# A change to a kernel

A Trainium2 kernel in raw Bass. Each change is traced through the code before it is run; then its result is given, and at the end why.

## The inputs

The reference program's inputs, by name, type and shape:

~~~text
x: float32 [50000, 96]
src: int32 [50000]
dst: int32 [50000]
edge_attr_4: float32 [50000, 4]
L1_gnn_W_node: float32 [96, 96]
L1_gnn_b_node: float32 [96]
L1_gnn_g_node: float32 [96]
L1_gnn_beta_node: float32 [96]
L1_gnn_W_edge: float32 [4, 96]
L1_gnn_b_edge: float32 [96]
L1_gnn_g_edge: float32 [96]
L1_gnn_beta_edge: float32 [96]
L1_gnn_W_msg: float32 [288, 96]
L1_gnn_b_msg: float32 [96]
L1_gnn_g_msg: float32 [96]
L1_gnn_beta_msg: float32 [96]
~~~

## The kernel

This version passes the check below. Parts that the changes do not touch are left out, as marked.

~~~python
import concourse.bass as bass
from concourse import mybir
from contextlib import ExitStack
F32 = mybir.dt.float32
I32 = mybir.dt.int32
ALU = mybir.AluOpType
ACT = mybir.ActivationFunctionType
AXX = mybir.AxisListType.X
P = 128
N = 50000
E = 50000
C = 96
ED = 4
EPS = 1e-5
W = 4
NODE_GROUPS = 98
NWIN = W * NODE_GROUPS
NPAD = NWIN * P
FULL_WIN = N // P
REST = N - FULL_WIN * P
T = 8
EDGE_GROUPS = 50
EPAD = EDGE_GROUPS * T * P
PAD_DST = NPAD
DUMP = NPAD + 1
TABLE_ROWS = NPAD + 1 + P
R = 15
ROW_GROUPS = FULL_WIN // R
CHUNK = E // (2 * EDGE_GROUPS)
NCHUNK = 2 * EDGE_GROUPS
SLOTS = 2
WP_E = 96
ROW = C + 2
HI, LO = 13, 32
A1 = C + 1
NACC = 2
# ... lines 37 to 43 left out
def wait(engine, sem, value):
    if not (isinstance(value, int) and value <= 0):
        engine.wait_ge(sem, value)
def is_last(i, n):
    return isinstance(i, int) and i == n - 1
def program(nc, x, src_g, dst_g, dst_row, dst_line, ea_t, ea_g, valid, w_node, b_node, g_node, beta_node, w_edge, b_edge,
            g_edge, beta_edge, w_msg, b_msg, g_msg, beta_msg, out):
    h1_tab = nc.dram_tensor("h1_tab", [N, C], F32, kind="Internal").ap()
    p_tab = nc.dram_tensor("p_tab", [NPAD, C], F32, kind="Internal").ap()
    q_tab = nc.dram_tensor("q_tab", [NPAD + 1, C], F32, kind="Internal").ap()
    sums = [nc.dram_tensor(f"sums{a}", [TABLE_ROWS, A1], F32, kind="Internal").ap() for a in range(NACC)]
    edge_rows = nc.dram_tensor("edge_rows", [EPAD, ROW], F32, kind="Internal").ap()
    src_p = nc.dram_tensor("src_p", [P, EDGE_GROUPS * T], I32, kind="Internal").ap()
    dst_q = nc.dram_tensor("dst_q", [P, EDGE_GROUPS * T], I32, kind="Internal").ap()
    msgs = [nc.dram_tensor(f"msgs{a}", [TABLE_ROWS, C], F32, kind="Internal").ap() for a in range(NACC)]
    whole = ExitStack()
    with whole:
        def keep(name, shape, dt=F32):
            return whole.enter_context(nc.sbuf_tensor(name, shape, dt))
        x1 = keep("x1", [P, NWIN * C])
        ident = keep("ident", [P, P])
        ones = keep("ones", [P, P])
        earlier = keep("earlier", [P, P])
        eps = keep("eps", [P, 1])
        dump_row = keep("dump_row", [P, 1])
        w_cat = keep("w_cat", [A1, 3 * C])
# ... lines 70 to 74 left out
        rows4 = keep("rows4", [P, 4 * C])
        kept = keep("kept", [P, NODE_GROUPS, 3 * W])
        grams = keep("grams", [C, 2, A1])
        starts = keep("starts", [1, 416], I32)
        flag = keep("flag", [1, 1], I32)
        line = keep("line", [P, P])
        v = Shared()
        v.edge_rows, v.src_p, v.dst_q, v.dst_line = edge_rows, src_p, dst_q, dst_line
        v.starts, v.flag, v.line, v.ea_g = starts, flag, line, ea_g
        v.x, v.src_g, v.dst_g, v.dst_row = x, src_g, dst_g, dst_row
        v.ea_t, v.valid, v.w_node, v.b_node = ea_t, valid, w_node, b_node
        v.g_node, v.beta_node, v.w_edge, v.b_edge = g_node, beta_node, w_edge, b_edge
        v.g_edge, v.beta_edge, v.w_msg, v.b_msg = g_edge, beta_edge, w_msg, b_msg
        v.g_msg, v.beta_msg, v.out, v.h1_tab = g_msg, beta_msg, out, h1_tab
        v.p_tab, v.q_tab, v.sums, v.msgs = p_tab, q_tab, sums, msgs
        v.x1, v.ident, v.ones, v.earlier = x1, ident, ones, earlier
        v.eps, v.dump_row, v.w_cat, v.w_ef = eps, dump_row, w_cat, w_ef
        v.w_e, v.be, v.ge, v.bte = w_e, be, ge, bte
        v.gn, v.btn, v.gm, v.btm = gn, btn, gm, btm
# ... lines 94 to 101 stand in the diff
    edges(nc, v, second=True)
    norm_rows_phase(nc, v)
    nodes(nc, v, last=True)
def setup_phase(nc, v):
    H = 2
    STEPS = ROW_GROUPS // H
    span = R * C
    main = FULL_WIN * P
    with ExitStack() as st:
        def sb(name, shape, dt=F32):
            return st.enter_context(nc.sbuf_tensor(name, shape, dt))
        def sem(name):
# ... lines 114 to 120 stand in the diff
        ids, consts = sem("ids"), sem("consts")
        weights, weights2 = sem("weights"), sem("weights2")
        x_in = [sem(f"x_in{u}") for u in range(H)]
        h_out = [sem(f"h_out{u}") for u in range(H)]
# ... lines 125 to 131 stand in the diff
        steps = STEPS
        with nc.Block() as block:
            @block.sync
            def _(sp):
                for dst, s in ((v.w_cat[0:C, 0:C], v.w_msg[0:C, :]), (v.w_cat[0:C, C:2 * C], v.w_msg[C:2 * C, :]),
                               (v.w_cat[0:C, 2 * C:], v.w_node[:, :]), (v.w_ef[:, :], v.w_msg[2 * C:3 * C, :]),
                               (v.w_e[:, :], v.w_edge[:, :]), (v.w_cat[C:A1, 2 * C:], v.b_node.rearrange("(a n) -> a n", a=1)),
                               (v.be, v.b_edge.rearrange("(n a) -> n a", a=1)), (v.ge, v.g_edge.rearrange("(n a) -> n a", a=1)),
                               (v.bte, v.beta_edge.rearrange("(n a) -> n a", a=1)), (v.gn, v.g_node.rearrange("(n a) -> n a", a=1)),
# ... lines 141 to 143 left out
                    sp.dma_start(dst, s).then_inc(weights, 16)
                def step(i):
                    for u in range(H):
                        g = H * i + u
                        wait(sp, x_free, g - H + 1)
                        sp.dma_start(xin[:, u, :], xv[:, bass.ds(g * span, span)]).then_inc(x_in[u], 16)
                loop(sp, steps, step)
                sp.wait_ge(x_free, ROW_GROUPS)
                sp.dma_start(xin[0:REST, 0, 0:C], v.x[main:N, :]).then_inc(rest_in, 16)
            @block.gpsimd
            def _(pool):
                pool.memset(v.ident[:, :], 0.0).then_inc(ids, 1)
# ... lines 156 to 185 stand in the diff
                    last = dve.bn_stats(bn[0:rows, u, r, :], xi[0:rows, r * C:(r + 1) * C])
                last.then_inc(chain, 1)
                m = [mom[0:rows, k, 0:nrow] for k in range(8)]
                me, se, mo, so = (bn[0:rows, u, 0:nrow, k] for k in (1, 2, 4, 5))
                wait(dve, chain, 5 * g + 1)
                dve.tensor_tensor(m[0], me, mo, ALU.add)
                dve.tensor_tensor(m[1], me, mo, ALU.subtract)
                dve.tensor_tensor(m[2], se, so, ALU.add).then_inc(chain, 1)
                wait(dve, chain, 5 * g + 2)
                dve.scalar_tensor_tensor(m[3], m[1], 0.25, m[1], ALU.mult, ALU.mult).then_inc(chain, 1)
                wait(dve, chain, 5 * g + 3)
                dve.scalar_tensor_tensor(m[4], m[2], 1.0 / C, m[3], ALU.mult, ALU.add).then_inc(var_ready, 1)
                wait(dve, std_ready, g + 1)
                dve.reciprocal(m[6], m[5]).then_inc(chain, 1)
                wait(dve, chain, 5 * g + 4)
                dve.scalar_tensor_tensor(m[7], m[0], -0.5, m[6], ALU.mult, ALU.mult).then_inc(chain, 1)
                wait(dve, chain, 5 * g + 5)
                wait(dve, h_out[u], 16 * stores)
                for r in range(nrow):
                    last = dve.tensor_scalar(xo[0:rows, r * C:(r + 1) * C], xi[0:rows, r * C:(r + 1) * C],
                                             m[6][:, r:r + 1], m[7][:, r:r + 1], ALU.mult, ALU.add)
                last.then_inc(x_free, 1)
            @block.vector
            def _(dve):
                dve.memset(v.w_cat[C:A1, 0:C], 0.0).then_inc(pads, 1)
                dve.memset(pad_row, -1e30).then_inc(pads, 1)
                def step(i):
                    for u in range(H):
                        norm(dve, P, R, xin[:, u, :], xout[:, u, :], u, H * i + u, x_in[u], 16 * (i + 1), i)
                loop(dve, steps, step)
                norm(dve, REST, 1, xin[:, 0, :], xout[:, 0, :], 0, ROW_GROUPS, rest_in, 16, STEPS)
            @block.scalar
            def _(act):
# ... lines 219 to 225 stand in the diff
                                   bias=v.eps[0:rows, :]).then_inc(std_ready, 1)
                def step(i):
                    for u in range(H):
                        g = H * i + u
                        root(P, R, g)
                        wait(act, x_free, g + 1)
                        act.activation(xout[:, u, :], xout[:, u, :], ACT.Relu).then_inc(h_ready, 1)
                        wait(act, h_ready, g + 1)
                        act.dma_start(hv[:, bass.ds(g * span, span)], xout[:, u, :]).then_inc(h_out[u], 16)
                loop(act, steps, step)
                root(REST, 1, ROW_GROUPS)
                act.wait_ge(x_free, ROW_GROUPS + 1)
                act.activation(xout[0:REST, 0, 0:C], xout[0:REST, 0, 0:C], ACT.Relu).then_inc(h_ready, 1)
                act.wait_ge(h_ready, ROW_GROUPS + 1)
                act.dma_start(v.h1_tab[main:N, :], xout[0:REST, 0, 0:C]).then_inc(rest_out, 16)
# ... lines 241 to 246 stand in the diff
        def sem(name):
            return st.enter_context(nc.semaphore(name + "p"))
        def part(dt, lo, n, rows=P):
            t = v.x1[0:rows, lo:lo + n]
            return t if dt == F32 else t.bitcast(dt)
        dg, sg, da, db = (part(I32, k * NT, NT) for k in range(4))
        hi, lo, t0, t1, t2, t3 = (part(I32, (4 + k) * NT, NT) for k in range(6))
        hif, lof, up = (part(F32, (10 + k) * NT, NT) for k in range(3))
# ... lines 255 to 257 left out
        base = 14 * NT + NT * (HI + LO) // 2
# ... lines 259 to 261 left out
        cnt, incl, one, sc = part(F32, o, 416, 1), part(F32, o + 416, 416, 1), part(F32, o + 832, 416, 1), part(F32, o + 1248, 8, 1)
# ... lines 263 to 265 left out
        loaded, chain, hot, crossed, moved, summed, stored = (sem(n) for n in ("loaded", "chain", "hot", "crossed", "moved", "summed", "stored"))
        with nc.Block() as block:
            @block.sync
            def _(sp):
                sp.dma_start(dg, v.dst_g).then_inc(loaded, 16)
                sp.dma_start(sg, v.src_g).then_inc(loaded, 16)
                sp.dma_start(da, v.dst_line[:, 0:EPAD].rearrange("a (p c) -> (a p) c", p=P)).then_inc(loaded, 16)
                sp.dma_start(db, v.dst_line[:, 1:EPAD + 1].rearrange("a (p c) -> (a p) c", p=P)).then_inc(loaded, 16)
                sp.wait_ge(crossed, 1)
                for k in range(T):
                    sp.dma_start(blocks[:, k * HI * LO:(k + 1) * HI * LO],
                                 cross[k * HI:(k + 1) * HI, k * LO:(k + 1) * LO]).then_inc(moved, 16)
                sp.wait_ge(stored, 32)
            @block.scalar
            def _(act):
                act.wait_ge(chain, 12)
                act.dma_start(v.src_p, t0).then_inc(stored, 16)
                act.dma_start(v.dst_q, t3).then_inc(stored, 16)
                act.wait_ge(stored, 32)
            @block.vector
            def _(dve):
# ... lines 287 to 328 left out
            def _(pe):
                pe.wait_ge(hot, 1)
                def step(i):
                    m = pe.matmul(ps[0:T * HI, 0:T * LO], oh_hi[:, bass.ds(i * T * HI, T * HI)],
                                  oh_lo[:, bass.ds(i * T * LO, T * LO)], start=isinstance(i, int) and i == 0,
                                  stop=is_last(i, EDGE_GROUPS), skip_group_check=True)
                    if is_last(i, EDGE_GROUPS):
                        m.then_inc(summed, 1)
                loop(pe, EDGE_GROUPS, step)
                pe.wait_ge(hot, 2)
                pe.matmul(ps1[0:1, 0:1], ups, v.ones[:, 0:1], start=True, stop=True).then_inc(summed, 1)
class EdgeStats:
    def __init__(self, nc, v, st, at):
        def sem(name):
            return st.enter_context(nc.semaphore(name + "e"))
# ... lines 344 to 399 left out
class Messages:
    def __init__(self, nc, v, st, got, gotq, msg, gathered, msg_free):
        def sb(name, shape):
            return st.enter_context(nc.sbuf_tensor(name + "m", shape, F32))
        def sem(name):
            return st.enter_context(nc.semaphore(name + "m"))
        def bank(name, n=1):
            return st.enter_context(nc.psum_tensor(name + "m", [P, n * 512], F32))
# ... lines 408 to 411 left out
        self.ps_ef, self.ps_msg, self.ps_gram = bank("ps_ef", self.HB), bank("ps_msg", self.HB), bank("ps_gram")
        self.ea_in, self.ef_mm, self.ef_relu, self.msg_mm, self.with_p, self.with_q, self.ready, self.gram_done, self.ones, self.out = (
            sem(n) for n in ("ea_in", "ef_mm", "ef_relu", "msg_mm", "with_p", "with_q", "ready", "gram_done", "ones", "out"))
# ... lines 415 to 433 left out
    def gram(self, pe, i, u, k):
        first = isinstance(i, int) and i == 0 and u == 0 and k == 0
        end = is_last(i, EDGE_GROUPS // 2) and u == 1 and k == T - 1
        m = pe.matmul(self.ps_gram[0:C, 0:A1], self.msg(u, k, 0, C), self.msg(u, k, 0, A1), start=first, stop=end,
                      skip_group_check=True)
        if k == T - 1:
            m.then_inc(self.gram_done, 1)
    def edge_relu(self, act, g):
        HB = self.HB
        for h in range(HB):
            wait(act, self.ef_mm, HB * g + h + 1)
            wait(act, self.msg_mm, HB * (g - 1) + h + 1)
            act.activation(self.ef[:, h * 512:h * 512 + 512], self.ps_ef[0:C, h * 512:h * 512 + 512], ACT.Relu,
                           bias=self.v.be).then_inc(self.ef_relu, 1)
# ... lines 448 to 457 left out
    def message_relu(self, act, g, u):
        for h in range(self.HB):
            wait(act, self.with_q, self.HB * g + h + 1)
            self.msg_free(act, g)
            act.activation(self.msg(u, slice(4 * h, 4 * h + 4), 0, C), self.got[:, u, 4 * h:4 * h + 4, 0:C],
                           ACT.Relu).then_inc(self.ready, 1)
    def finish_dve(self, dve):
        dve.wait_ge(self.gram_done, EDGE_GROUPS)
        dve.tensor_copy(self.v.grams[:, 1, :], self.ps_gram[0:C, 0:A1]).then_inc(self.out, 1)
        dve.wait_ge(self.out, 1)
def gather_phase(nc, v, second):
    H = 2
    STEPS = EDGE_GROUPS // H
    tag = "g2" if second else "g1"
    with ExitStack() as st:
        def sb(name, shape, dt=F32):
            return st.enter_context(nc.sbuf_tensor(name + tag, shape, dt))
        def sem(name):
            return st.enter_context(nc.semaphore(name + tag))
        idx = [sb("src", [P, H, T], I32), sb("row", [P, H, T], I32)]
        dst = sb("dst", [P, H, T], I32)
        got = sb("got", [P, H, T, C if second else ROW])
        gotq = sb("gotq", [P, H, T, C]) if second else None
        rows = sb("rows", [P, H, T, ROW]) if second else got
# ... lines 482 to 488 stand in the diff
        def msg(u, k, c0, c1):
            return rows[:, u, k, c0:c1]
        if second:
            m = Messages(nc, v, st, got, gotq, msg, gathered, lambda act, g: wait(act, m.gram_done, g - 1))
        else:
            es = EdgeStats(nc, v, st, 0)
        with nc.Block() as block:
# ... lines 496 to 518 stand in the diff
                def step(i):
                    loads(i, 1)
                    store(i, 0)
                    if not is_last(i, STEPS):
                        loads(i + 1, 0)
                    store(i, 1)
                loop(sp, STEPS, step)
                if not second:
                    es.finish_sp(sp)
                for u in range(H):
                    sp.wait_ge(stored[u], 16 * STEPS)
            @block.gpsimd
            def _(pool):
                def step(i):
                    for u in range(H):
                        wait(pool, idx_in[u], 16 * (NI + 1) * (i + 1))
                        if second:
                            wait(pool, m.ready, m.HB * (2 * i + u - 1))
                        else:
                            wait(pool, stored[u], 16 * i)
# ... lines 539 to 546 left out
            def _(dve):
                for u in range(H):
                    dve.memset(rows[:, u, :, C:A1], 1.0).then_inc(ready, 1)
                def step(i):
                    for u in range(H):
                        wait(dve, idx_in[u], 16 * (NI + 1) * (i + 1))
                        wait(dve, stored[u], 16 * i)
                        dve.tensor_copy(rows[:, u, :, A1], dst[:, u, :]).then_inc(dst_set, 1)
                        if second:
                            m.add_parts(dve, i, u)
                        else:
                            es.take(dve, i, u)
# ... lines 559 to 561 left out
            def _(pe):
                pe.wait_ge(ready, H)
                def step(i):
# ... lines 565 to 578 left out
            def _(act):
                act.wait_ge(ready, H)
                def step(i):
                    for u in range(H):
                        if second:
                            m.edge_relu(act, 2 * i + u)
                            wait(act, stored[u], 16 * i)
                            m.message_relu(act, 2 * i + u, u)
                        else:
                            es.relus(act, i, u)
                loop(act, STEPS, step)
                if not second:
                    es.finish_act(act)
def scatter_phase(nc, v, second):
    H = 2
    STEPS = EDGE_GROUPS // H
# ... lines 595 to 599 left out
        def sb(name, shape, dt=F32):
            return st.enter_context(nc.sbuf_tensor(name + tag, shape, dt))
        def sem(name):
            return st.enter_context(nc.semaphore(name + tag))
        def bank(name, n=1):
            return st.enter_context(nc.psum_tensor(name + tag, [P, n * 512], F32))
        src, dst, rows = (sb(n, [P, H, T], I32) for n in ("src", "dst", "rows"))
# ... lines 607 to 615 left out
            tot = sb("tot", [P, H, T, C])
# ... lines 617 to 631 left out
        totals, copied, turn, ready = (sem(n) for n in ("totals", "copied", "turn", "ready"))
# ... lines 633 to 688 left out
                def step(i):
                    gather(i, 1)
                    scatter(i, 0)
                    if not is_last(i, STEPS):
                        gather(i + 1, 0)
                    scatter(i, 1)
# ... lines 695 to 775 left out
                def step(i):
                    for u in range(H):
                        if second:
                            m.edge_relu(act, H * i + u)
                            m.message_relu(act, H * i + u, u)
                        else:
                            es.relus(act, i, u)
# ... lines 783 to 785 left out
def scattered_node_phase(nc, v, last):
    H = 2
    STEPS = NODE_GROUPS // H
# ... lines 789 to 791 left out
    WP = W * P
    with ExitStack() as st:
        def sb(name, shape, dt=F32):
            return st.enter_context(nc.sbuf_tensor(name + tag, shape, dt))
        def sem(name):
            return st.enter_context(nc.semaphore(name + tag))
        def bank(name, n=1):
            return st.enter_context(nc.psum_tensor(name + tag, [P, n * 512], F32))
        xs = sb("xs", [P, H, W, C])
        sa, sb_ = sb("sa", [P, H, W, width]), sb("sb", [P, H, W, width])
        xn = sb("xn", [P, H, W, C])
        ht = sb("ht", [A1, H, WP])
        ps_t, ps_o = bank("ps_t", H), bank("ps_o", H if last else W)
        mine = sb("mine", [P, H, 3 * W])
        y = sb("y", [P, H, W, C if last else A1])
        if last:
            fin = sb("fin", [P, H, W, C])
        else:
            pq = sb("pq", [P, H, W, 2 * C])
            bn, mom = sb("bn", [P, H, W, 6]), sb("mom", [P, H, 8, W])
# ... lines 812 to 817 left out
        stored = [sem(f"stored{u}") for u in range(H)]
        xw = v.x[0:FULL_WIN * P, :].rearrange("(w p) f -> p w f", p=P)
# ... lines 820 to 824 left out
        with nc.Block() as block:
# ... lines 826 to 946 left out
            def _(pe):
                if not last:
                    pe.wait_ge(ready, H)
                def step(i):
                    for u in range(H):
# ... lines 952 to 965 left out
                        else:
# ... lines 967 to 972 left out
                            for w in range(W):
                                first = isinstance(i, int) and i == 0 and u == 0 and w == 0
                                end = is_last(i, STEPS) and u == H - 1 and w == W - 1
                                m = pe.matmul(ps_gram[0:C, 0:A1], y[:, u, w, 0:C], y[:, u, w, :], start=first, stop=end,
                                              skip_group_check=True)
# ... lines 978 to 980 left out
            def _(act):
                def step(i):
                    for u in range(H):
# ... lines 984 to 991 left out
                        if last:
                            wait(act, fin_ready, g - 1)
                            act.activation(y[:, u, :, :], ps_o[:, u * 512:u * 512 + W * C].rearrange("p (w c) -> p w c", w=W),
                                           ACT.Relu).then_inc(y_ready, 1)
                            wait(act, fin_ready, g + 1)
                            if is_last(i, STEPS) and u == H - 1:
                                k = FULL_WIN - W * g
                                act.dma_start(v.out[W * g * P:FULL_WIN * P, :].rearrange("(w p) f -> p w f", p=P),
                                              fin[:, u, 0:k, :]).then_inc(stored[u], 16)
                                act.dma_start(v.out[FULL_WIN * P:N, :], fin[0:REST, u, k, :]).then_inc(stored[u], 16)
                            else:
                                act.dma_start(v.out[bass.ds(g * WP, WP), :].rearrange("(w p) f -> p w f", p=P),
                                              fin[:, u, :, :]).then_inc(stored[u], 16)
                        else:
                            o = ps_o[:, :].rearrange("p (w c) -> p w c", w=W)
                            wait(act, stored[u], 32 * i)
                            act.activation(pq[:, u, :, :], o[:, :, 0:2 * C], ACT.Copy).then_inc(pq_ready, 1)
                            wait(act, gram_done, g - 1)
                            act.activation(y[:, u, :, 0:C], o[:, :, 2 * C:3 * C], ACT.Relu).then_inc(y_ready, 1)
                            wait(act, pq_ready, g + 1)
                            for t, part in ((v.p_tab, pq[:, u, :, 0:C]), (v.q_tab, pq[:, u, :, C:2 * C])):
                                act.dma_start(t[bass.ds(g * WP, WP), :].rearrange("(p w) f -> p w f", w=W), part
                                              ).then_inc(stored[u], 16)
# ... lines 1015 to 1020 stand in the diff
        scrap = st.enter_context(nc.sbuf_tensor("scrap_n", [C, C], F32))
        ps = st.enter_context(nc.psum_tensor("ps_rows", [P, 512], F32))
        chain, std_ready, diag_ready, rows_mm = (st.enter_context(nc.semaphore(n)) for n in ("chain_n", "std_n", "diag_n", "rows_n"))
        s = v.small
        with nc.Block() as block:
            @block.vector
            def _(dve):
                n = [0]
                def link(ins):
# ... lines 1030 to 1051 left out
            def _(act):
                for l in range(2):
                    act.wait_ge(chain, 8 * l + 4)
                    act.activation(s[:, 9 * l + 4:9 * l + 5], s[:, 9 * l + 3:9 * l + 4], ACT.Sqrt, bias=v.eps[0:C, :]).then_inc(std_ready, 1)
            @block.tensor
            def _(pe):
                pe.wait_ge(diag_ready, 4)
                pe.matmul(ps[:, 0:4 * C], v.ones[0:C, :], diag[:, :, :].rearrange("p k c -> p (k c)"),
                          start=True, stop=True).then_inc(rows_mm, 1)
_OUT = ((N, C), "float32")
def kernel(x, src, dst, edge_attr_4, L1_gnn_W_node, L1_gnn_b_node, L1_gnn_g_node, L1_gnn_beta_node, L1_gnn_W_edge,
# ... lines 1063 to 1066 left out
    def padded(a, fill):
# ... lines 1068 to 1070 left out
    valid = np.zeros((1, NPAD), np.float32)
# ... lines 1072 to 1091 left out
~~~

## The check

Each version is built for the chip and then run in the instruction-level simulator with its race detector on. The run must end, and the outputs must be finite and agree with the reference within bounds. A version can fail by a data race, a semaphore race, a deadlock, NaN or inf, wrong values, a read of memory that it has not written, or a refusal by the build. The simulator fills memory that was never written with NaN and refuses most reads of bytes that still belong to an earlier tile. The race detector takes semaphore waits and drains, with what follows from them, as order. Queue order serves between TensorE's matmuls and transposes, except in the row-tile case below; on another engine it does not order a compute instruction's write after an earlier compute instruction's read, whatever the distance. It also counts as data races, when nothing orders them, two engines on one PSUM bank and 32-partition quadrant, reads included; two matmuls from different row tiles of one tiling mode into one bank and quadrant; and two Pool instructions in which different Q7 cores both read or both write the same 16 partitions, the cores being counted from each operand's start partition. A wait on an engine's compute instruction covers its earlier compute instructions. Most reads of SBUF or PSUM bytes last written under another tensor's name are refused, padding included.

## Change 1, to the kernel above

~~~diff
--- before.py
+++ after.py
@@ -94,8 +94,10 @@
         v.small, v.rows4, v.kept, v.grams = small, rows4, kept, grams
         setup_phase(nc, v)
         plan_phase(nc, v)
-        layers(nc, v, fast=False)
+        layers(nc, v, fast=True)
 def layers(nc, v, fast):
+    if not fast:
+        zero_phase(nc, v)
     edges, nodes = (gather_phase, sorted_node_phase) if fast else (scatter_phase, scattered_node_phase)
     edges(nc, v, second=False)
     nodes(nc, v, last=False)
@@ -114,7 +116,6 @@
             return st.enter_context(nc.semaphore(name))
         xin = v.x1[:, 0:H * span].rearrange("p (u c) -> p u c", u=H)
         xout = v.x1[:, H * span:2 * H * span].rearrange("p (u c) -> p u c", u=H)
-        zero = v.x1[:, 2 * H * span:2 * H * span + 32 * A1]
         pad_row = v.x1[0:1, 17000:17000 + C]
         bn = sb("bn", [P, H, R, 6])
         mom = sb("mom", [P, 8, R])
@@ -125,7 +126,7 @@
         chain, var_ready, std_ready, xn_ready, h_ready = (sem(n) for n in ("chain", "var_ready", "std_ready", "xn_ready", "h_ready"))
         x_free = sem("x_free")
         pads = sem("pads")
-        zeroed = sem("zeroed")
+        padded = sem("padded")
         rest_in, rest_out = sem("rest_in"), sem("rest_out")
         xv = v.x[0:main, :].rearrange("(p t) f -> p (t f)", p=P)
         hv = v.h1_tab[0:main, :].rearrange("(p t) f -> p (t f)", p=P)
@@ -156,30 +157,19 @@
                 pool.memset(v.earlier[:, :], 1.0).then_inc(ids, 1)
                 pool.memset(v.ones[:, :], 1.0).then_inc(ids, 1)
                 pool.memset(v.eps[:, :], EPS).then_inc(ids, 1)
-                pool.memset(zero, 0.0).then_inc(ids, 1)
                 pool.iota(v.dump_row[:, :], [[0, 1]], base=DUMP, channel_multiplier=1,
                           allow_small_or_imprecise_dtypes=True).then_inc(ids, 1)
                 pool.iota(v.line[:, :], [[1, P]], base=0, channel_multiplier=0,
                           allow_small_or_imprecise_dtypes=True).then_inc(ids, 1)
-                pool.wait_ge(ids, 7)
+                pool.wait_ge(ids, 6)
                 pool.affine_select(out=v.ident[:, :], in_=v.ident[:, :], compare_op=ALU.not_equal, fill=1.0,
                                    base=0, pattern=[[-1, P]], channel_multiplier=1).then_inc(consts, 1)
                 pool.affine_select(out=v.earlier[:, :], in_=v.earlier[:, :], compare_op=ALU.is_gt, fill=0.0,
                                    base=0, pattern=[[-1, P]], channel_multiplier=1).then_inc(consts, 1)
                 pool.wait_ge(consts, 2)
-                n_zero = 0
-                for tab, wdt in [(s, A1) for s in v.sums] + [(m, C) for m in v.msgs]:
-                    rows = TABLE_ROWS // P
-                    for r0 in range(0, rows, 32):
-                        r1 = min(r0 + 32, rows)
-                        pool.dma_start(tab[r0 * P:r1 * P, :].rearrange("(p r) f -> p (r f)", p=P),
-                                       zero[:, 0:(r1 - r0) * wdt]).then_inc(zeroed, 16)
-                        n_zero += 1
-                    pool.dma_start(tab[rows * P:TABLE_ROWS, :], zero[0:TABLE_ROWS - rows * P, 0:wdt]).then_inc(zeroed, 16)
-                    n_zero += 1
                 pool.wait_ge(pads, 2)
-                pool.dma_start(v.q_tab[PAD_DST:PAD_DST + 1, :], pad_row).then_inc(zeroed, 16)
-                pool.wait_ge(zeroed, 16 * (n_zero + 1))
+                pool.dma_start(v.q_tab[PAD_DST:PAD_DST + 1, :], pad_row).then_inc(padded, 16)
+                pool.wait_ge(padded, 16)
             def norm(dve, rows, nrow, xi, xo, u, g, loaded, loads, stores):
                 wait(dve, loaded, loads)
                 for r in range(nrow):
@@ -219,7 +209,7 @@
                 act.dma_start(v.rows4[0:1, C:2 * C], v.b_msg.rearrange("(a n) -> a n", a=1)).then_inc(weights2, 16)
                 act.wait_ge(weights, 16 * 14)
                 act.wait_ge(weights2, 16)
-                act.wait_ge(ids, 7)
+                act.wait_ge(ids, 6)
                 def root(rows, nrow, g):
                     wait(act, var_ready, g + 1)
                     act.activation(mom[0:rows, 5, 0:nrow], mom[0:rows, 4, 0:nrow], ACT.Sqrt,
@@ -241,6 +231,28 @@
                 for u in range(H):
                     act.wait_ge(h_out[u], 16 * steps)
                 act.wait_ge(rest_out, 16)
+def zero_phase(nc, v):
+    BR = 32
+    rows = TABLE_ROWS // P
+    zero = v.x1[:, 0:BR * A1]
+    with nc.semaphore("blank") as blank, nc.semaphore("zeroed") as zeroed:
+        with nc.Block() as block:
+            @block.vector
+            def _(dve):
+                dve.memset(zero, 0.0).then_inc(blank, 1)
+            @block.sync
+            def _(sp):
+                sp.wait_ge(blank, 1)
+                n = 0
+                for tab, wdt in [(s, A1) for s in v.sums] + [(m, C) for m in v.msgs]:
+                    for r0 in range(0, rows, BR):
+                        r1 = min(r0 + BR, rows)
+                        sp.dma_start(tab[r0 * P:r1 * P, :].rearrange("(p r) f -> p (r f)", p=P),
+                                     zero[:, 0:(r1 - r0) * wdt]).then_inc(zeroed, 16)
+                        n += 1
+                    sp.dma_start(tab[rows * P:TABLE_ROWS, :], zero[0:TABLE_ROWS - rows * P, 0:wdt]).then_inc(zeroed, 16)
+                    n += 1
+                sp.wait_ge(zeroed, 16 * n)
 def plan_phase(nc, v):
     NT = EDGE_GROUPS * T
     with ExitStack() as st:
@@ -482,7 +494,7 @@
         idx_in = [sem(f"idx_in{u}") for u in range(H)]
         gathered = [sem(f"gathered{u}") for u in range(H)]
         stored = [sem(f"stored{u}") for u in range(H)]
-        dst_set, turn, ready = sem("dst_set"), sem("turn"), sem("ready")
+        dst_set, turn, sp_turn, ready = sem("dst_set"), sem("turn"), sem("sp_turn"), sem("ready")
         tables = [v.p_tab, v.q_tab] if second else [v.h1_tab]
         indices = [v.src_p, v.dst_q] if second else [v.src_g]
         NI = len(tables)
@@ -496,23 +508,24 @@
             @block.sync
             def _(sp):
                 def loads(i, u):
+                    g = H * i + u
                     wait(sp, gathered[u], 16 * NI * T * i)
-                    wait(sp, dst_set, 2 * i + u - 1)
-                    g = 2 * i + u
                     for ix, src in zip(idx, indices):
                         sp.dma_start(ix[:, u, :], src[:, bass.ds(g * T, T)]).then_inc(idx_in[u], 16)
+                    wait(sp, dst_set, g - 1)
                     sp.dma_start(dst[:, u, :], v.dst_g[:, bass.ds(g * T, T)]).then_inc(idx_in[u], 16)
                     if second:
                         m.load(sp, g)
                     else:
                         es.load(sp, i, u)
                 def store(i, u):
-                    g = 2 * i + u
+                    g = H * i + u
+                    wait(sp, dst_set, g + 1)
+                    sp.sem_inc(sp_turn, 1)
                     if second:
                         wait(sp, m.ready, m.HB * (g + 1))
                     else:
                         wait(sp, gathered[u], 16 * T * (i + 1))
-                    wait(sp, dst_set, g + 1)
                     sp.dma_start(v.edge_rows[bass.ds(g * T * P, T * P), :].rearrange("(p k) c -> p (k c)", p=P),
                                  rows[:, u, :, :].rearrange("p k c -> p (k c)")).then_inc(stored[u], 16)
                 loads(0, 0)
@@ -1015,6 +1028,365 @@
                 loop(act, STEPS, step)
                 act.wait_ge(stored[0], (1 if last else 2) * 16 * STEPS)
                 act.wait_ge(stored[1], (16 * STEPS + 16) if last else 32 * STEPS)
+def sorted_node_phase(nc, v, last):
+    H = 2
+    STEPS = NODE_GROUPS // H
+    tag = "sd" if last else "sc"
+    WP = W * P
+    RS = W * SLOTS
+    with ExitStack() as st:
+        def sb(name, shape, dt=F32):
+            return st.enter_context(nc.sbuf_tensor(name + tag, shape, dt))
+        def sem(name):
+            return st.enter_context(nc.semaphore(name + tag))
+        def bank(name, n=1):
+            return st.enter_context(nc.psum_tensor(name + tag, [P, n * 512], F32))
+        er = sb("er", [WP_E, H, W, SLOTS * ROW])
+        base = sb("base", [WP_E, RS])
+        rel = sb("rel", [WP_E, H, RS])
+        hot = sb("hot", [WP_E, H, RS, P])
+        xn = sb("xn", [P, H, W, C])
+        ht = sb("ht", [A1, H, WP])
+        mine = sb("mine", [P, H, 3 * W])
+        y = sb("y", [P, H, W, C if last else A1])
+        ps_agg, ps_t = bank("ps_agg", H), bank("ps_t")
+        if last:
+            tot = sb("tot", [P, H, W, C])
+            fin = sb("fin", [P, H, W, C])
+            ps_o = bank("ps_o", 1)
+        else:
+            xs = sb("xs", [P, H, W, C])
+            pq = sb("pq", [P, H, W, 2 * C])
+            bn, mom = sb("bn", [P, H, W, 6]), sb("mom", [P, H, 8, W])
+            ps_o = bank("ps_o", W)
+            ps_gram = bank("ps_gram")
+        names = ("base_set", "rel_ready", "hot_ready", "agg_mm", "deg_chain", "x1_ready", "stats_chain", "var_ready",
+                 "std_ready", "rstd_ready", "scaled", "xn_ready", "t_mm", "ht_ready", "o_mm", "pq_ready", "y_ready",
+                 "gram_done", "kept_it", "took", "agg_used", "tot_chain", "tot_ready", "pool_chain", "y_scaled",
+                 "fin_ready", "turn", "act_turn", "sp_turn", "ready")
+        (base_set, rel_ready, hot_ready, agg_mm, deg_chain, x1_ready, stats_chain, var_ready, std_ready, rstd_ready,
+         scaled, xn_ready, t_mm, ht_ready, o_mm, pq_ready, y_ready, gram_done, kept_it, took, agg_used, tot_chain,
+         tot_ready, pool_chain, y_scaled, fin_ready, turn, act_turn, sp_turn, ready) = (sem(n) for n in names)
+        rows_in = [sem(f"rows_in{u}") for u in range(H)]
+        x_in = [sem(f"x_in{u}") for u in range(H)]
+        stored = [sem(f"stored{u}") for u in range(H)]
+        xw = v.x[0:FULL_WIN * P, :].rearrange("(w p) f -> p w f", p=P)
+        K_END = FULL_WIN - W * (NODE_GROUPS - 1)
+        def at(i, u, d):
+            return i + (u + d) // H, (u + d) % H
+        def pipe(engine, body):
+            body(0)
+            body(1)
+            with engine.Fori(2, STEPS - 1) as i:
+                body(i)
+            body(STEPS - 1)
+        def is_first(i, u):
+            return isinstance(i, int) and i == 0 and u == 0
+        def is_end(i, u):
+            return is_last(i, STEPS) and u == H - 1
+        def before(i, u):
+            return None if is_first(i, u) else at(i, u, -1)
+        def after(i, u, d=1):
+            a = at(i, u, d)
+            return None if isinstance(a[0], int) and a[0] >= STEPS else a
+        with nc.Block() as block:
+            @block.sync
+            def _(sp):
+                def load_rows(i, u):
+                    g = H * i + u
+                    _, first_rows = nc.values_load_multi_w_load_instructions(
+                        v.starts[0:1, bass.ds(W * g, W)], engines=(sp.engine,), min_val=0, max_val=E,
+                        skip_runtime_bounds_check_because="sums of counts of E edges are at most E")
+                    wait(sp, agg_mm, g - 1)
+                    sp.sem_inc(sp_turn, 1)
+                    for w in range(W):
+                        sp.dma_start(er[:, u, w, :], v.edge_rows[bass.ds(first_rows[w], WP_E * SLOTS), :]
+                                     .rearrange("(p r) c -> p (r c)", p=WP_E)).then_inc(rows_in[u], 16)
+                def load_x(i, u):
+                    g = H * i + u
+                    wait(sp, kept_it, g - 1)
+                    wait(sp, xn_ready, g - 1)
+                    if is_end(i, u):
+                        k = K_END
+                        sp.dma_start(xs[:, u, 0:k, :], xw[:, FULL_WIN - k:FULL_WIN, :]).then_inc(x_in[u], 16)
+                        sp.dma_start(xs[0:REST, u, k, :], v.x[FULL_WIN * P:N, :]).then_inc(x_in[u], 16)
+                        nothing = v.valid[0:1, N:N + C]
+                        sp.dma_start(xs[REST:P, u, k, :], nothing.to_broadcast([P - REST, C])).then_inc(x_in[u], 16)
+                        sp.dma_start(xs[:, u, k + 1, :], nothing.to_broadcast([P, C])).then_inc(x_in[u], 16)
+                        assert k + 2 == W
+                        wait(sp, o_mm, g - 1)
+                        sp.dma_start(ht[C:A1, u, :], v.valid[:, g * WP:(g + 1) * WP]).then_inc(x_in[u], 16)
+                    else:
+                        sp.dma_start(xs[:, u, :, :], xw[:, bass.ds(W * g, W), :]).then_inc(x_in[u], 16)
+                def store(i, u):
+                    g = H * i + u
+                    if last:
+                        wait(sp, fin_ready, g + 1)
+                        if is_end(i, u):
+                            k = K_END
+                            sp.dma_start(v.out[W * g * P:FULL_WIN * P, :].rearrange("(w p) f -> p w f", p=P),
+                                         fin[:, u, 0:k, :]).then_inc(stored[u], 16)
+                            sp.dma_start(v.out[FULL_WIN * P:N, :], fin[0:REST, u, k, :]).then_inc(stored[u], 16)
+                        else:
+                            sp.dma_start(v.out[bass.ds(g * WP, WP), :].rearrange("(w p) f -> p w f", p=P),
+                                         fin[:, u, :, :]).then_inc(stored[u], 16)
+                    else:
+                        wait(sp, pq_ready, g + 1)
+                        for t, c0 in ((v.p_tab, 0), (v.q_tab, W * C)):
+                            sp.dma_start(t[bass.ds(g * WP, WP), :].rearrange("(p w) f -> p (w f)", w=W),
+                                         pq[:, u, :, :].rearrange("p w c -> p (w c)")[:, c0:c0 + W * C]).then_inc(stored[u], 16)
+                load_rows(0, 0)
+                load_rows(0, 1)
+                if not last:
+                    load_x(0, 0)
+                def step(i):
+                    for u in range(H):
+                        if after(i, u, 2):
+                            load_rows(*after(i, u, 2))
+                        if after(i, u) and not last:
+                            load_x(*after(i, u))
+                        if before(i, u):
+                            store(*before(i, u))
+                pipe(sp, step)
+                store(STEPS - 1, H - 1)
+                for u in range(H):
+                    sp.wait_ge(stored[u], (16 * STEPS + 16 * u) if last else 32 * STEPS)
+            @block.gpsimd
+            def _(pool):
+                def take_factors(i, u):
+                    g = H * i + u
+                    wait(pool, xn_ready, g - 1)
+                    pool.sem_inc(turn, 1)
+                    pool.tensor_copy(mine[:, u, :], v.kept[:, bass.ds(g, 1), :].rearrange("p a c -> p (a c)")).then_inc(took, 1)
+                def node_part(i, u):
+                    g = H * i + u
+                    a_node, c_node = (v.rows4[:, k * C:(k + 1) * C].unsqueeze(1).to_broadcast([P, W, C]) for k in (0, 1))
+                    wait(pool, y_ready, g + 1)
+                    pool.tensor_tensor(y[:, u, :, :], y[:, u, :, :], a_node, ALU.mult).then_inc(pool_chain, 1)
+                    wait(pool, pool_chain, 2 * g + 1)
+                    pool.tensor_tensor(y[:, u, :, :], y[:, u, :, :], c_node, ALU.add).then_inc(pool_chain, 1)
+                    wait(pool, pool_chain, 2 * g + 2)
+                    pool.sem_inc(turn, 1)
+                    pool.tensor_tensor(y[:, u, :, :].rearrange("p w c -> p (w c)"), y[:, u, :, :].rearrange("p w c -> p (w c)"),
+                                       v.x1[:, bass.ds(g * W * C, W * C)], ALU.add).then_inc(y_scaled, 1)
+                if last:
+                    take_factors(0, 0)
+                def step(i):
+                    for u in range(H):
+                        g = H * i + u
+                        if last:
+                            if after(i, u):
+                                take_factors(*after(i, u))
+                            if before(i, u):
+                                node_part(*before(i, u))
+                        else:
+                            wait(pool, x1_ready, g + 1)
+                            wait(pool, scaled, g + 1)
+                            pool.sem_inc(turn, 1)
+                            pool.tensor_copy(v.x1[:, bass.ds(g * W * C, W * C)], xs[:, u, :, :].rearrange("p w c -> p (w c)"))
+                            pool.tensor_copy(v.kept[:, bass.ds(g, 1), :].rearrange("p a c -> p (a c)"), mine[:, u, :]).then_inc(kept_it, 1)
+                pipe(pool, step)
+                if last:
+                    node_part(STEPS - 1, H - 1)
+            @block.vector
+            def _(dve):
+                for r in range(SLOTS):
+                    for w in range(W):
+                        dve.memset(base[:, w * SLOTS + r:w * SLOTS + r + 1], float(w * P))
+                if not last:
+                    for u in range(H):
+                        dve.memset(ht[C:A1, u, :], 1.0)
+                        dve.memset(y[:, u, :, C:A1], 1.0)
+                dve.sem_inc(ready, 1)
+                dve.drain().then_inc(base_set, 1)
+                def one_hot(i, u):
+                    g = H * i + u
+                    wait(dve, rows_in[u], 16 * W * (i + 1))
+                    wait(dve, base_set, g + 1)
+                    dst = er[:, u, :, :].rearrange("p w (r c) -> p (w r) c", r=SLOTS)[:, :, A1]
+                    dve.tensor_tensor(rel[:, u, :], dst, base[:, :], ALU.subtract).then_inc(rel_ready, 1)
+                    wait(dve, rel_ready, g + 1)
+                    wait(dve, agg_mm, g - 1)
+                    dve.tensor_scalar(base[:, :], base[:, :], float(WP), None, ALU.add).then_inc(base_set, 1)
+                    dve.tensor_tensor(hot[:, u, :, :], rel[:, u, :].unsqueeze(2).to_broadcast([WP_E, RS, P]),
+                                      v.line[0:WP_E, :].unsqueeze(1).to_broadcast([WP_E, RS, P]), ALU.is_equal).then_inc(hot_ready, 1)
+                def sums(u):
+                    return ps_agg[:, u * 512:u * 512 + W * A1].rearrange("p (w c) -> p w c", w=W)
+                def make_x1(i, u):
+                    g = H * i + u
+                    m = [mom[:, u, k, :] for k in range(8)]
+                    agg = sums(u)
+                    wait(dve, agg_mm, g + 1)
+                    wait(dve, kept_it, g - 1)
+                    dve.tensor_copy(mine[:, u, 2 * W:], agg[:, :, C])
+                    dve.tensor_scalar(m[0], agg[:, :, C], 1.0, None, ALU.max).then_inc(deg_chain, 1)
+                    wait(dve, deg_chain, 2 * g + 1)
+                    dve.reciprocal(m[1], m[0]).then_inc(deg_chain, 1)
+                    wait(dve, deg_chain, 2 * g + 2)
+                    wait(dve, x_in[u], 16 * STEPS + 4 * 16 if is_end(i, u) else 16 * (i + 1))
+                    for w in range(W):
+                        op = dve.scalar_tensor_tensor(xs[:, u, w, :], agg[:, w, 0:C], m[1][:, w:w + 1], xs[:, u, w, :],
+                                                      ALU.mult, ALU.add)
+                    op.then_inc(x1_ready, 1)
+                    wait(dve, x1_ready, g + 1)
+                    for w in range(W):
+                        op = dve.bn_stats(bn[:, u, w, :], xs[:, u, w, :])
+                    op.then_inc(stats_chain, 1)
+                    wait(dve, stats_chain, 3 * g + 1)
+                    me, se, mo, so = (bn[:, u, :, k] for k in (1, 2, 4, 5))
+                    dve.tensor_tensor(m[2], me, mo, ALU.add)
+                    dve.tensor_tensor(m[3], me, mo, ALU.subtract)
+                    dve.tensor_tensor(m[4], se, so, ALU.add).then_inc(stats_chain, 1)
+                    wait(dve, stats_chain, 3 * g + 2)
+                    dve.scalar_tensor_tensor(m[5], m[3], 0.25, m[3], ALU.mult, ALU.mult).then_inc(stats_chain, 1)
+                    wait(dve, stats_chain, 3 * g + 3)
+                    dve.scalar_tensor_tensor(m[6], m[4], 1.0 / C, m[5], ALU.mult, ALU.add).then_inc(var_ready, 1)
+                def factors(i, u):
+                    g = H * i + u
+                    wait(dve, std_ready, g + 1)
+                    dve.reciprocal(mine[:, u, 0:W], mom[:, u, 7, :]).then_inc(rstd_ready, 1)
+                    wait(dve, rstd_ready, g + 1)
+                    dve.scalar_tensor_tensor(mine[:, u, W:2 * W], mom[:, u, 2, :], -0.5, mine[:, u, 0:W], ALU.mult, ALU.mult
+                                             ).then_inc(scaled, 1)
+                def message_part(i, u):
+                    g = H * i + u
+                    a_msg, c_msg = (v.rows4[:, k * C:(k + 1) * C] for k in (2, 3))
+                    agg = sums(u)
+                    wait(dve, agg_mm, g + 1)
+                    wait(dve, fin_ready, g - 1)
+                    dve.tensor_tensor(tot[:, u, :, :], agg[:, :, 0:C], a_msg.unsqueeze(1).to_broadcast([P, W, C]),
+                                      ALU.mult).then_inc(tot_chain, 1)
+                    wait(dve, tot_chain, g + 1)
+                    for w in range(W):
+                        op = dve.scalar_tensor_tensor(tot[:, u, w, :], c_msg, agg[:, w, C:A1], tot[:, u, w, :], ALU.mult, ALU.add)
+                    op.then_inc(agg_used, 1)
+                def finish(i, u):
+                    g = H * i + u
+                    wait(dve, agg_used, g + 1)
+                    wait(dve, stored[u], 16 * i)
+                    wait(dve, y_scaled, g + 1)
+                    dve.tensor_tensor(fin[:, u, :, :], tot[:, u, :, :], y[:, u, :, :], ALU.add).then_inc(fin_ready, 1)
+                one_hot(0, 0)
+                def step(i):
+                    for u in range(H):
+                        if last:
+                            message_part(i, u)
+                            if after(i, u):
+                                one_hot(*after(i, u))
+                            if before(i, u):
+                                finish(*before(i, u))
+                        else:
+                            make_x1(i, u)
+                            if after(i, u):
+                                one_hot(*after(i, u))
+                            factors(i, u)
+                pipe(dve, step)
+                if last:
+                    finish(STEPS - 1, H - 1)
+                else:
+                    dve.wait_ge(gram_done, NODE_GROUPS)
+                    dve.tensor_copy(v.grams[:, 0, :], ps_gram[0:C, 0:A1]).then_inc(ready, 1)
+                    dve.wait_ge(ready, 2)
+            @block.tensor
+            def _(pe):
+                pe.wait_ge(base_set, 1)
+                def aggregate(i, u):
+                    g = H * i + u
+                    wait(pe, hot_ready, g + 1)
+                    wait(pe, agg_used if last else x1_ready, g - 1)
+                    for w in range(W):
+                        for r in range(SLOTS):
+                            m = pe.matmul(ps_agg[:, u * 512 + w * A1:u * 512 + (w + 1) * A1], hot[:, u, w * SLOTS + r, :],
+                                          er[:, u, w, r * ROW:r * ROW + A1], start=r == 0, stop=r == SLOTS - 1)
+                    m.then_inc(agg_mm, 1)
+                def turn_rows(i, u):
+                    g = H * i + u
+                    wait(pe, xn_ready, g + 1)
+                    wait(pe, ht_ready, g)
+                    for w in range(W):
+                        m = pe.transpose(ps_t[0:C, w * P:(w + 1) * P], xn[:, u, w, :], v.ident[:, :])
+                    m.then_inc(t_mm, 1)
+                def products(i, u):
+                    g = H * i + u
+                    wait(pe, ht_ready, g + 1)
+                    wait(pe, y_ready, g)
+                    if is_end(i, u) and not last:
+                        wait(pe, x_in[u], 16 * STEPS + 4 * 16)
+                    for w in range(W):
+                        if last:
+                            m = pe.matmul(ps_o[:, w * C:(w + 1) * C], ht[:, u, w * P:(w + 1) * P], v.w_cat[:, 2 * C:],
+                                          start=True, stop=True)
+                        else:
+                            m = pe.matmul(ps_o[:, w * 512:w * 512 + 3 * C], ht[:, u, w * P:(w + 1) * P], v.w_cat[:, :],
+                                          start=True, stop=True)
+                    m.then_inc(o_mm, 1)
+                def gram(i, u):
+                    g = H * i + u
+                    wait(pe, y_ready, g + 1)
+                    for w in range(W):
+                        m = pe.matmul(ps_gram[0:C, 0:A1], y[:, u, w, 0:C], y[:, u, w, :], start=is_first(i, u) and w == 0,
+                                      stop=is_end(i, u) and w == W - 1, skip_group_check=True)
+                    m.then_inc(gram_done, 1)
+                aggregate(0, 0)
+                def step(i):
+                    for u in range(H):
+                        if before(i, u):
+                            products(*before(i, u))
+                        if after(i, u):
+                            aggregate(*after(i, u))
+                        turn_rows(i, u)
+                        if before(i, u) and not last:
+                            gram(*before(i, u))
+                pipe(pe, step)
+                products(STEPS - 1, H - 1)
+                if not last:
+                    gram(STEPS - 1, H - 1)
+            @block.scalar
+            def _(act):
+                def norm(i, u):
+                    g = H * i + u
+                    if last:
+                        wait(act, took, g + 1)
+                    else:
+                        wait(act, scaled, g + 1)
+                    wait(act, t_mm, g - 1)
+                    if last:
+                        act.sem_inc(act_turn, 1)
+                    for w in range(W):
+                        rows = v.x1[:, bass.ds(g * W * C + w * C, C)] if last else xs[:, u, w, :]
+                        op = act.activation(xn[:, u, w, :], rows, ACT.Identity, scale=mine[:, u, w:w + 1],
+                                            bias=mine[:, u, W + w:W + w + 1])
+                    op.then_inc(xn_ready, 1)
+                def outputs(i, u):
+                    g = H * i + u
+                    wait(act, o_mm, g + 1)
+                    if last:
+                        wait(act, fin_ready, g - 1)
+                        act.activation(y[:, u, :, :], ps_o[:, 0:W * C].rearrange("p (w c) -> p w c", w=W), ACT.Relu).then_inc(y_ready, 1)
+                    else:
+                        o = ps_o[:, :].rearrange("p (w c) -> p w c", w=W)
+                        wait(act, stored[u], 32 * i)
+                        pq_ = pq[:, u, :, :].rearrange("p w c -> p (w c)").rearrange("p (t w c) -> p w t c", t=2, w=W)
+                        act.activation(pq_, o[:, :, 0:2 * C].rearrange("p w (t c) -> p w t c", t=2), ACT.Copy).then_inc(pq_ready, 1)
+                        wait(act, gram_done, g - 1)
+                        act.activation(y[:, u, :, 0:C], o[:, :, 2 * C:3 * C], ACT.Relu).then_inc(y_ready, 1)
+                def turned(i, u):
+                    g = H * i + u
+                    wait(act, t_mm, g + 1)
+                    wait(act, o_mm, g - 1)
+                    act.activation(ht[0:C, u, :], ps_t[0:C, :], ACT.Relu).then_inc(ht_ready, 1)
+                def step(i):
+                    for u in range(H):
+                        if not last:
+                            g = H * i + u
+                            wait(act, var_ready, g + 1)
+                            act.activation(mom[:, u, 7, :], mom[:, u, 6, :], ACT.Sqrt, bias=v.eps[:, :]).then_inc(std_ready, 1)
+                        norm(i, u)
+                        if before(i, u):
+                            outputs(*before(i, u))
+                        turned(i, u)
+                pipe(act, step)
+                outputs(STEPS - 1, H - 1)
 def norm_rows_phase(nc, v):
     with ExitStack() as st:
         diag = st.enter_context(nc.sbuf_tensor("diag", [C, 4, C], F32))
~~~

### Trace

1. Hunks in order.
- `layers(nc, v, fast=True)`: selects `gather_phase` and `sorted_node_phase`. `zero_phase` runs only when `not fast`.
- Setup: drops `zero` and the table zeroing, renames `zeroed` to `padded`, and lowers the `ids` count from 7 to 6 on Pool and ACT.
- `zero_phase`: new, not reached on this path.
- `gather_phase`: new `sp_turn`. In `loads` the `dst_set` wait moves below the index loads; in `store` it moves up.
- `sorted_node_phase`: new. Buffers `er`, `base`, `rel`, `hot`, `xn`, `ht`, `mine`, `y`, plus `xs`/`pq`/`bn`/`mom` or `tot`/`fin`. Banks `ps_agg` (2), `ps_t` (1), `ps_o` (4 or 1), `ps_gram` (1). 36 semaphores.

2. Setup. The `ids` increments are ident, earlier, ones, eps, `dump_row` and `line`, which makes 6, equal to both waits. The pad row DMA waits `pads` 2 and its end is awaited by `padded` 16. The zeroed tables `sums` and `msgs` are not named in any printed line of the fast path, so their lost zeroing costs nothing there.

3. Gather. Can the early index loads upset DVE's wait on `idx_in[u]`? Round i+1 loads need `gathered[u]` at 16·NI·T·(i+1). Those gathers follow Pool's wait for `idx_in[u]` at 16·(NI+1)·(i+1), so round i is already complete when later increments start. Moreover `store(i, 0)` has waited `dst_set` 2i+1 before `loads(i + 1, 0)`, and `store(i-1, 1)` has waited 2i before `loads(i, 1)`. The move changes no real order.

4. Space in the first node phase. PSUM is 2+1+4+1 = 8 banks. SBUF per partition: er 6272, base 32, rel 64, hot 8192, xn 3072, ht 4096, mine 96, y 3104, xs 3072, pq 6144, bn 192, mom 256, so 34592 bytes. With `x1` at 150528 and roughly 13 KB of other kept tensors the total is near 198 KB. The Trainium skill gives about 208 KiB (212992 bytes) usable, so this fits by more than 5 KiB.

5. Row loads. `load_rows(g)` reads 192 rows from at most row 50000, ending at 50192, below EPAD 51200. The gather phase writes all 51200 rows and awaits `stored`. A reload of `er[u]` waits `agg_mm` g-1, so group g-2 is consumed. DVE waits `rows_in[u]` at 64(i+1), and PE follows through `hot_ready`. The lines that compute `starts`, and the order of the edges in the data, are left out; the sums rest on them.

6. First trips of the first node phase, for deadlock.
- g=0: aggregate(0) after hot(0); `make_x1(0)`; one_hot(1); ACT sqrt gives `std_ready` 1; factors give `scaled` 1; norm gives `xn_ready` 1; turn_rows gives `t_mm` 1; turned gives `ht_ready` 1. SP loads rows 2 at `agg_mm` 1 and x for group 1.
- g=1: products(0) needs `ht_ready` 1, then ACT outputs(0) need `o_mm` 1, gram(0) needs `y_ready` 1. SP's store(0) needs `pq_ready` 1.
- A middle g repeats this: products(g-1) waits `y_ready` g-1, supplied by outputs(g-2) before turned(g-1). No cycle appears.

7. Last trip. K_END = 390-388 = 2, so `k + 2 == W` holds. `x_in[1]` gets 48 ordinary DMAs and five final ones, 53·16 = 848; the wait is 16·49+64 = 848. The final write of `ht[C:A1, 1, :]` waits `o_mm` 96, so products(95) has read that row. Counts agree.

8. Reuse and same-engine hazards in the first node phase.
- Is `rel[u]` rewritten before the hot of g-2 has read it? `base_set` g+1 comes from the add in one_hot(g-1), after that hot on DVE, and a wait covers earlier instructions. It closes.
- `hot` and `er` close on `agg_mm` g-1; `ps_agg` on `x1_ready` g-1; `ps_t` on `ht_ready` g; `ps_o` on `y_ready` g; `y` on `gram_done` g-1; `pq` on `stored` 32i.
- `base` is rewritten after `rel_ready` g+1.
- `ps_agg` groups in one bank run one after another, each closed before the next `start`, so clearing the written-bits loses no sum.

9. Who writes row C of `ht` in the first node phase? `turned` writes `ht[0:C, u, :]` only. The row comes from `dve.memset(ht[C:A1, u, :], 1.0)`, ordered before PE by the drain and `base_set` 1. The end group gets `v.valid` by DMA. Every byte that `products` reads is written.

10. The same question for `last=True`. The allocation is fresh: `ht = sb("ht", [A1, H, WP])` with tag "sd". The memset stands under `if not last:` together with the one for `y`. The other writer of that row is in `load_x`, called only as `if not last: load_x(0, 0)` and `if after(i, u) and not last`. The remaining writer, `act.activation(ht[0:C, u, :], ps_t[0:C, :], ACT.Relu)`, stops at partition 95. So nothing writes partition 96 of `ht` in the last phase.

11. Is partition 96 read there? `products` with `last` issues `pe.matmul(ps_o[:, w * C:(w + 1) * C], ht[:, u, w * P:(w + 1) * P], v.w_cat[:, 2 * C:], ...)`. `ht` has A1 = 97 partitions and the slice takes all of them; `w_cat[:, 2 * C:]` also has 97, with `b_node` in row 96. The read occurs at products(0), g=0, first window, and each later one. Its bytes were either never written or last written under an earlier phase's tensor. The function is printed whole, so no hidden line can supply the row.

12. Remaining last-phase places, briefly. `mine` is refilled by `take_factors` after `xn_ready` g-1. `message_part(g)` waits `fin_ready` g-1, which finish(g-2) gives in step g-1. `finish` waits `stored[u]` 16i before rewriting `fin`. `y` is rewritten after `fin_ready` g-1. `ps_o` in one bank is guarded by `y_ready` g. Nothing there comes before products(0) as a certain fault.

13. Weighing. The gather edits and the first node phase close on their waits. The unset bias row of `ht` in the last node phase is read on every schedule by the first product of that phase. Whether the bytes are stale under another name or plain NaN, the read itself is of memory this tensor never wrote. The forecast is a refused or uninitialised read at that matmul.

Verdict before the run: it reads memory that it has not written, or goes out of bounds (chance of passing: 4 in 100).

### Result

The version read memory that it had not written, or went out of bounds.

~~~text
RuntimeError: Attempt to read data for sbuf tensor htsd (id: 56) accessed memory that's potentially conflicting with
  - rowsg2 (line 486, 
~~~

## Trying a fix

Steps 10 and 11 found this fault. The refused tensor `htsd` is `ht` with tag "sd"; the cut message names `rowsg2`, the second gather phase's `rows`, as conflicting. The repair must write partition 96 of both `ht` halves before the first product, as the DVE memset does when `not last`.

~~~diff
--- before.py
+++ after.py
@@ -1194,7 +1194,7 @@
                     for w in range(W):
                         dve.memset(base[:, w * SLOTS + r:w * SLOTS + r + 1], float(w * P))
-                if not last:
-                    for u in range(H):
-                        dve.memset(ht[C:A1, u, :], 1.0)
+                for u in range(H):
+                    dve.memset(ht[C:A1, u, :], 1.0)
+                    if not last:
                         dve.memset(y[:, u, :, C:A1], 1.0)
                 dve.sem_inc(ready, 1)
~~~

The memsets now run in both node phases, before the drain that gives `base_set` 1, for which PE waits before any matmul. ACT writes only partitions 0 to 95, so row 96 stays 1.0 and adds `b_node`. In the last group the row also stays 1.0 for padding nodes, but their outputs are not stored. No space or semaphore count changes. The remaining risk is a fault in the last phase that the refused read hid. Chance of passing: 85 in 100.

The patched version passed the check.

The run confirms that the fault is gone and that the refused read hid no second fault that the check finds; the patched version was not run on a chip. The patch cures the fault: row 96 of `ht` gets a real writer in both node phases. It gives up no overlap that the code shows and no part of the change; the last phase only gains two one-partition memsets before its drain.

## Why change 1 failed

The check's own rule decides: most reads of SBUF or PSUM bytes last written under another tensor's name are refused, padding included. Before the change `fast=False` ran `scattered_node_phase`, so this `ht` and its conditional memset did not exist; which line fills the bias row there is left out.

A chip would be harmed too, by the code: stale values from that row would multiply `b_node` in row 96 of `w_cat`, giving a wrong bias wherever `b_node` is nonzero and the stale value is not 1.0 (not run).

The trace in hindsight. The forecast was right. Steps 10 and 11 decided it, and both hold. The recount agrees: 36 semaphores, 34592 bytes, `x_in[1]` at 53·16 = 848, row 50192 below 51200.

Step 13 left open stale bytes or NaN; the message settles it as stale bytes under another name. Step 5 rested on left-out lines for `starts`, and step 4's 13 KB on partly unseen tensors. The trace named no second fault, and the pass of the patched version agrees with that in the simulator.

To carry over. When one function serves two phases through a flag and each phase allocates its tensors afresh, list for every partition an instruction reads the writer under each flag value, the constant bias row included.
